# A change to a kernel

A Trainium2 kernel in raw Bass. Each change is traced through the code before it is run; then its result is given, and at the end why.

## The inputs

The reference program's inputs, by name, type and shape:

~~~text
x: float32 [2, 512, 1024]
ctx_4096: float32 [2, 1024, 1024]
L0_attn_Wqkv: float32 [1024, 768]
L0_attn_bqkv: float32 [768]
L0_attn_Wo: float32 [256, 1024]
L0_attn_bo: float32 [1024]
L0_xattn_x1_scale: float32 [1]
L0_xattn_x1_zp: float32 [1]
L0_xattn_x2_scale: float32 [1]
L0_xattn_x2_zp: float32 [1]
L0_ffn_c1_w: float32 [16, 1024]
L0_ffn_c2_w: float32 [3584, 16]
L0_ffn_w1: float32 [3584, 1024]
L0_ffn_w2t: float32 [3584, 1024]
~~~

## The kernel

This version passes the check below. Parts that the changes do not touch are left out, as marked.

~~~python
from contextlib import ExitStack
import concourse.bass as bass
from concourse import mybir
P = 128
F32 = mybir.dt.float32
F32R = mybir.dt.float32r
BF16 = mybir.dt.bfloat16
ALU = mybir.AluOpType
ACT = mybir.ActivationFunctionType
AX = mybir.AxisListType
KB = 1024
BANK = 512
U1_BANK = 4
RING = 6
EPS = 1e-5
# ... lines 16 to 20 left out
def job_order():
    both = lambda kind, a: [(kind, a, 0), (kind, a, 1)]
    jobs = both("T1", 0) + both("T1", 1) + both("T1", 2) + [("V", 0, 0)] + both("T1", 3) + [("V", 0, 1)]
    jobs += [("Q", 0, 0), ("Q", 0, 1)] + both("T1", 4) + [("Q", 0, 2)] + both("T1", 5)
    jobs += [("Q", 0, 3)] + both("T1", 6) + both("T1", 7)
    jobs += [("S", 0, i) for i in range(4)]
# ... lines 27 to 38 stand in the diff
    for t in range(2, 6):
        jobs += both("T3", t)
    jobs += [("U", 0)] + both("T3", 6) + both("T3", 7)
    return jobs
# ... lines 43 to 56 left out
def nth(*job):
    return JOBS.index(job)
# ... lines 59 to 62 left out
def nth_chain(rnd, t):
    return next(n for n, (r, first, count) in enumerate(CHAINS) if r == rnd and first <= t < first + count)
def decoder_layer(nc, x_in, ctx_in, wqkv, bqk, bv, wo, bo, s1, z1, s2, z2, c1, c2, w1, w2, out):
    D = x_in.shape[2]
    NT = x_in.shape[0]
    NB = 2
    TB = NT // NB
    KD = D // P
    HD = wqkv.shape[3]
    DC = HD // P
# ... lines 73 to 78 left out
    SB = TB * P
    SCALE = 1.0 / 16.0
    assert (D, NT, HD, GH, SB, HD ** 0.5) == (1024, 8, 256, BANK // 2, BANK, 1 / SCALE)
    base = (nc.sbuf_base + 31) // 32 * 32
    def at(name, kb, shape, dt):
        t = nc.alloc_sbuf_tensor_at(name, shape, dt, offset=base + int(kb * KB))
        size = 2 if dt == BF16 else 4
        for d in shape[1:]:
            size *= d
        assert base + int(kb * KB) + size <= nc.sbuf_usable_end, name
        return t
# ... lines 90 to 95 left out
    q_hi, q_lo, k_hi, k_lo, v_hi, v_lo = (
        [at(f"{n}{b}", 144 + 24 * b + 4 * i, [P, TB, HD] if n[0] == "v" else [P, DC, SB], F32R) for b in range(NB)]
        for i, n in enumerate(("q_hi", "q_lo", "k_hi", "k_lo", "v_hi", "v_lo")))
    xn = at("xn", 192, [P, 2, D], F32)
    ctx_raw = at("ctx_raw", 48, [P, 2, D], F32)
    ctx_slot = [ctx_raw[:, 0, :], ctx_raw[:, 1, :], xn[:, 0, :], xn[:, 1, :]]
    probs = at("probs", 56, [P, TB, SB], F32)
# ... lines 103 to 115 stand in the diff
    q1T = at("q1T", 160, [P, 2, KD, P], BF16)
    xn3 = [at(f"xn3_{i}", kb, [P, D], F32) for i, kb in enumerate((112, 116, 144, 148))]
    c1_raw = at("c1_raw", 120, [P, KD, RANK], F32)
    c1_cut = at("c1_cut", 121, [P, KD, SLOTS, RANK], F32R)
    H = KD // 2
    T_hi = {n: at(f"T{n}_hi", 96 + 16 * i, [P, H, SB], F32R) for i, n in enumerate((1, 2, 4))}
# ... lines 122 to 156 left out
    eps, eps_root, uncentre = (consts[:, i:i + 1] for i in range(3))
    order = small("order", [P, BLK], BF16)
    stats = small("stats", [P, NT, 12], F32)
    sdev = small("sdev", [P, NT], F32)
    mv = small("mv", [P, NT, 2], F32)
    rstd = small("rstd", [P, NT], F32)
    nmr = small("nmr", [P, NT], F32)
    qp = small("qp", [P, 4], F32)
    qd = small("qd", [P, 8], F32)
    inv1, inv2, s12, d1, d2, cs, rb_mul, rb_add = (qd[:, i:i + 1] for i in range(8))
    smax = small("smax", [P, NT], F32)
    nbias = small("nbias", [P, NT], F32)
    qmul = small("qmul", [P, NT], F32)
    qadd = small("qadd", [P, NT], F32)
    psum_row = small("psum_row", [P, NT], F32)
    q1_sum = small("q1_sum", [P, NT], F32)
    pinv = small("pinv", [P, NT], F32)
# ... lines 174 to 183 stand in the diff
            return ctx.enter_context(nc.semaphore(name))
        x_loaded = [sem(f"x_loaded{t}") for t in range(NT)]
        W_loaded = [[sem(f"W_loaded{i}_{h}") for h in range(2)] for i in range(3)]
# ... lines 187 to 199 left out
        qp_ready = sem("qp_ready")
        mm_done = sem("mm_done")
        hi_done = sem("hi_done")
# ... lines 203 to 208 stand in the diff
        normed = sem("normed")
        vbias_added = sem("vbias_added")
        W_hi_done = sem("W_hi_done")
        V_hi_done = sem("V_hi_done")
        W_lo_done = sem("W_lo_done")
        bo_added = sem("bo_added")
# ... lines 215 to 217 left out
        Wo_lo_done = sem("Wo_lo_done")
        ctx_scaled = sem("ctx_scaled")
        ctx_rounded = sem("ctx_rounded")
        q2_done = sem("q2_done")
        q1_rounded = sem("q1_rounded")
        q1_done = sem("q1_done")
        q1T_done = sem("q1T_done")
# ... lines 225 to 231 stand in the diff
        corr_added = sem("corr_added")
        c1_done = sem("c1_done")
        u1_done = sem("u1_done")
# ... lines 235 to 252 left out
        h_hi_done = sem("h_hi_done")
        h_lo_done = sem("h_lo_done")
        unit_done = sem("unit_done")
# ... lines 256 to 261 stand in the diff
        NU = 2 * NT
        PAIRS = NT // 2
        def cuts_before(g):
# ... lines 265 to 297 left out
        def _(sp):
# ... lines 299 to 309 left out
            for dst, src in ((bqk_s[:, :], bqk), (bv_b[:, :], bv.partition_broadcast(P)),
                             (bo_b[:, :], bo.partition_broadcast(P))):
                sp.dma_start(dst, src).then_inc(bias_loaded, 16)
# ... lines 313 to 317 left out
            sp.wait_ge(mm_done, nth("T1", 7, 1) + 1)
            for i in range(NB * KD):
                if i >= 4:
                    sp.wait_ge(q2_done, i - 3)
                sp.dma_start(ctx_slot[i % 4], ctx_in[i]).then_inc(ctx_loaded[i % 4], 16)
            def load_r(g, i):
                r, a = divmod(i, 2)
                sp.dma_start(raws[i][:, :, :].rearrange("p k m -> p (k m)"),
                             w1[g * GJ + r][:, a * BANK:(a + 1) * BANK]).then_inc(r_loaded[i], 16)
# ... lines 327 to 331 left out
            sp.wait_ge(mm_done, nth("O", 1, 1) + 1)
# ... lines 333 to 336 left out
            sp.wait_ge(mm_done, nth("WO", 7, 1) + 1)
# ... lines 338 to 366 left out
        def _(pool):
# ... lines 368 to 371 left out
            for n, i in enumerate(W_ORDER):
                for h in range(2):
# ... lines 374 to 377 left out
                    k = slice(h * KD // 2, (h + 1) * KD // 2)
                    nc.gpsimd.tensor_tensor(W_lo[:, i, k, :], W_raw[:, i, k, :], W_hi[:, i, k, :].bitcast(F32),
                                            ALU.subtract).then_inc(W_lo_done, 1)
            pool.wait_ge(bias_loaded, 48)
# ... lines 382 to 404 stand in the diff
                                        ALU.subtract).then_inc(Wo_lo_done, 1)
# ... lines 406 to 422 stand in the diff
                           allow_small_or_imprecise_dtypes=True).then_inc(order_ready, 1)
            def lo_A(g, i, raw, hi, lo):
                pool.wait_ge(A_hi_done, cuts_before(g) + (i + 1))
                nc.gpsimd.tensor_tensor(lo[:, :, :], raw[:, :, :], hi[:, :, :].bitcast(F32), ALU.subtract).then_inc(A_lo_done, 1)
            def lo_w2(g, j):
                pool.wait_ge(w2_hi_done, g * GJ + (j + 1))
                nc.gpsimd.tensor_tensor(w2_lo[:, j, :], w2_raw[:, j, :], w2_hi[:, j, :].bitcast(F32), ALU.subtract).then_inc(w2_lo_done, 1)
            def plain_lo(g, i):
                lo_A(g, i, raws[i], (slot0, slot1, slot2, cut_tmp)[i], (lo_A11, lo_r12, lo_r21, lo_r22)[i])
            steps = [0]
            def T_step(dst, a, b, op, half):
                k = slice(2 * half, 2 * half + 2)
                a, b = (v[:, k, :].bitcast(F32) for v in (a, b))
                nc.gpsimd.tensor_tensor(dst[:, k, :], a, b, op).then_inc(T_summing, 1)
# ... lines 437 to 448 left out
            def sum_T3(half):
                T_step(T3_part, B22[0], B12[0], ALU.subtract, half)
                T_step(T3_part, T3_part, B22[1], ALU.add, half)
                T_step(T_raw[3], T3_part, B12[1], ALU.subtract, half)
            def lo_T(n, half):
                pool.wait_ge(T_hi_done, 2 * (1, 2, 4, 3).index(n) + half + 1)
# ... lines 455 to 462 stand in the diff
            pool.wait_ge(mm_done, nth("XA", NT - 1, 1) + 1)
            sum_T1(0)
            sum_T1(1)
# ... lines 466 to 485 left out
            def combine(g, n, dst, a, b, op):
                nc.gpsimd.tensor_tensor(dst[:, :, :], a[:, :, :], b[:, :, :], op).then_inc(comb_done, 1)
# ... lines 488 to 504 left out
                lo_A(g, 6, r22, slot0, lo_r22)
        @block.scalar
        def _(act):
# ... lines 508 to 516 stand in the diff
                    act.wait_ge(mm_done, nth("T1", t - 2, 1) + 1)
                if rnd == 1 and t < 2:
# ... lines 519 to 527 stand in the diff
                                     scale=mul[:, t:t + 1]).then_inc(normed, 1)
            def hi_T(rnd, t, h):
                job = ("T1" if rnd == 0 else "T3", t, h)
                act.wait_ge(mm_done, nth(*job) + 1)
                nc.scalar.activation(
                    xT_hi[t // TB][:, 4 * h:4 * h + 4, (t % TB) * P:(t % TB + 1) * P],
                    job_bank(*job)[:, :].rearrange("p (k m) -> p k m", k=4), ACT.Copy).then_inc(hi_done, 1)
            def hi_W(i, h):
                act.wait_ge(W_loaded[i][h], 16)
                k = slice(h * KD // 2, (h + 1) * KD // 2)
                nc.scalar.activation(W_hi[:, i, k, :], W_raw[:, i, k, :], ACT.Copy).then_inc(W_hi_done, 1)
            def hi_Q(b, c):
                act.wait_ge(mm_done, nth("Q", b, c) + 1)
# ... lines 541 to 544 left out
                dst = (q_hi if c < DC else k_hi)[b]
                nc.scalar.activation(dst[:, c % DC, :], job_bank("Q", b, c)[:, :], ACT.Identity,
                                     bias=bqk_s[:, c:c + 1], scale=1.0).then_inc(hi_done, 1)
            def hi_V(b, i):
                act.wait_ge(vbias_added, 2 * b + i + 1)
                if (b, i) == (0, 0):
                    for s, pv in enumerate(value_halves(0, 0)):
                        last = nc.scalar.activation(v_hi[0][:, s, :], pv, ACT.Copy)
                    last.then_inc(hi_done, 1)
                    return
                nc.scalar.activation(v_hi[b][:, 2 * i:2 * i + 2, :],
                                     job_bank("V", b, i)[:, :].rearrange("p (t d) -> p t d", t=2),
                                     ACT.Copy).then_inc(hi_done, 1)
            def exp(b, i):
                n = b * TB + i
                act.wait_ge(nbias_ready, n + 1)
                if b == 0 and i == 0:
                    act.wait_ge(mm_done, nth("V", 0, 1) + 1)
                if b == 1:
                    act.wait_ge(mm_done, nth("PT", 0, i) + 1)
                nc.scalar.activation(probs[:, i, :], job_bank("S", b, i)[:, :], ACT.Exp, bias=nbias[:, n:n + 1],
                                     scale=SCALE, accum_out=psum_row[:, n:n + 1]).then_inc(exp_done, 1)
            def hi_PT(b, i):
                act.wait_ge(mm_done, nth("PT", b, i) + 1)
                nc.scalar.activation(pT_hi[:, :, i * P:(i + 1) * P],
                                     job_bank("PT", b, i)[:, :].rearrange("p (k m) -> p k m", k=TB),
# ... lines 571 to 577 stand in the diff
                                     scale=inv2).then_inc(ctx_scaled, 1)
            def copy_q1T(t):
                act.wait_ge(q1T_done, t + 1)
                if t >= 2:
                    act.wait_ge(mm_done, nth("XA", t - 2, 1) + 1)
                nc.scalar.activation(q1T[:, t % 2, :, :], q1T_bank.rearrange("p (k m) -> p k m", k=KD),
                                     ACT.Copy).then_inc(q1T_copied, 1)
            def centre_q1(t):
# ... lines 586 to 592 stand in the diff
                                     accum_out=q1_sum[:, t:t + 1]).then_inc(q1_done, 1)
            def hi_A(g, i, src, slot):
                nc.scalar.activation(slot[:, :, :], src[:, :, :], ACT.Copy).then_inc(A_hi_done, 1)
            def plain_hi(g, i):
                if i == 0:
                    if g == 0:
                        act.wait_ge(mm_done, nth("O", 1, 1) + 1)
# ... lines 600 to 603 left out
            def hi_w2(g, j):
                act.wait_ge(w2_loaded[j], g * 16 + 16)
                if isinstance(g, int) and g == 0:
                    act.wait_ge(mm_done, nth("XA", NT - 1, 1) + 1)
                nc.scalar.activation(w2_hi[:, j, :], w2_raw[:, j, :], ACT.Copy).then_inc(w2_hi_done, 1)
            def hi_T_sum(n, half):
                act.wait_ge(T_summing, {1: 3, 2: 8, 4: 12, 3: 17}[n] + {1: 3, 2: 2, 4: 2, 3: 3}[n] * half)
                k = slice(2 * half, 2 * half + 2)
                nc.scalar.activation(T_hi[n][:, k, :], T_raw[n][:, k, :], ACT.Copy).then_inc(T_hi_done, 1)
            def copy_p1(g):
                act.wait_ge(prod_done, fast(g, 4, 0))
                nc.scalar.activation(p1, bank[0][:, :], ACT.Copy).then_inc(p1_copied, 1)
            def hi_u(b):
                if b == 0:
                    act.wait_ge(mm_done, nth("U", 0) + 1)
                else:
                    act.wait_ge(u1_done, 1)
                nc.scalar.activation(u_stack[:, b * SB:(b + 1) * SB], u_bank[b][:, :], ACT.Copy).then_inc(u_hi_done, 1)
# ... lines 622 to 628 left out
            def both(f, *a):
                f(*a, 0)
                f(*a, 1)
# ... lines 632 to 666 left out
            for i in range(4):
                scale_ctx(i)
            for c in range(4):
                hi_Q(1, c)
                scale_ctx(2 * c + 4)
                scale_ctx(2 * c + 5)
# ... lines 673 to 681 stand in the diff
            nc.scalar.activation(Wo_hi[:, :, :], Wo_raw[:, :, :], ACT.Copy).then_inc(Wo_hi_done, 1)
# ... lines 683 to 695 stand in the diff
            centre_q1(0)
            norm(1, 2)
            centre_q1(1)
            copy_q1T(0)
            norm(1, 3)
            centre_q1(2)
            copy_q1T(1)
            centre_q1(3)
            roots(1, 4)
            copy_q1T(2)
# ... lines 706 to 741 stand in the diff
            plain_hi(0, 2)
            plain_hi(0, 3)
            hi_w2(0, 0)
# ... lines 745 to 783 left out
        def _(dve):
            chained = [0]
            def link(ins, off=0):
                chained[0] += 1
                ins.then_inc(vec, 1)
                dve.wait_ge(vec, chained[0] + off)
            def free(ins):
                ins.then_inc(bank_free, 1)
            def stats_of(t, kind=None):
                for n in range(2):
                    if kind:
                        dve.wait_ge(bank_free, nth(kind, t, n) + 1)
# ... lines 796 to 818 stand in the diff
                    job = ("T1" if rnd == 0 else "T3", t, h)
                    dve.wait_ge(hi_done, nth_hi(*job) + 1)
                    k, m = slice(4 * h, 4 * h + 4), slice((t % TB) * P, (t % TB + 1) * P)
                    free(nc.vector.tensor_tensor(
                        xT_lo[t // TB][:, k, m], job_bank(*job)[:, :].rearrange("p (k m) -> p k m", k=4),
                        xT_hi[t // TB][:, k, m].bitcast(F32), ALU.subtract))
            def lo_Q(b, c):
                dve.wait_ge(hi_done, nth_hi("Q", b, c) + 1)
# ... lines 827 to 830 left out
            def lo_V(b, i):
                dve.wait_ge(mm_done, nth("V", b, i) + 1)
                if (b, i) == (0, 0):
# ... lines 834 to 836 left out
                    dve.wait_ge(hi_done, nth_hi("V", 0, 0) + 1)
# ... lines 838 to 842 left out
                nc.vector.tensor_tensor(
                    pv, pv, bv_b[:, :].rearrange("p (o d) -> p o d", o=1).to_broadcast([P, 2, HD]),
                    ALU.add).then_inc(vbias_added, 1)
                dve.wait_ge(hi_done, nth_hi("V", b, i) + 1)
                free(nc.vector.tensor_tensor(v_lo[b][:, 2 * i:2 * i + 2, :], pv,
                                             v_hi[b][:, 2 * i:2 * i + 2, :].bitcast(F32), ALU.subtract))
            def maxima(b):
                for i in range(TB):
                    n = b * TB + i
                    dve.wait_ge(mm_done, nth("S", b, i) + 1)
                    link(nc.vector.reduce_max(smax[:, n:n + 1], job_bank("S", b, i)[:, :], AX.X))
                    nc.vector.tensor_scalar(nbias[:, n:n + 1], smax[:, n:n + 1], -SCALE, None,
                                            ALU.mult).then_inc(nbias_ready, 1)
# ... lines 856 to 860 left out
            def lo_PT(b, i):
                dve.wait_ge(hi_done, nth_hi("PT", b, i) + 1)
                m = slice(i * P, (i + 1) * P)
                free(nc.vector.tensor_tensor(pT_lo[:, :, m],
                                             job_bank("PT", b, i)[:, :].rearrange("p (k m) -> p k m", k=TB),
# ... lines 866 to 880 stand in the diff
                nc.vector.tensor_scalar(r, r, QMAX, ROUND, ALU.min, ALU.add).then_inc(ctx_rounded, 1)
            def round_q1(t):
                r = xn[:, t % 2, :]
                dve.wait_ge(normed, NT + t + 1)
                nc.vector.tensor_scalar(r, r, QMAX, ROUND, ALU.min, ALU.add).then_inc(q1_rounded, 1)
            def copy_CB(b):
                for n in range(2):
                    dve.wait_ge(mm_done, nth("CB", b, n) + 1)
                    free(nc.vector.tensor_scalar(corr[:, b, n * BANK:(n + 1) * BANK], job_bank("CB", b, n)[:, :],
                                                 cs, None, ALU.mult))
            def row_biases():
                dve.wait_ge(q1_done, NT)
                nc.vector.tensor_scalar(rowbias[:, :], q1_sum[:, :], rb_mul, rb_add, ALU.mult,
# ... lines 894 to 904 stand in the diff
                    quarter = slice(32 * q, 32 * q + 32)
                    lo = u_stack[quarter, b * SB:(b + 1) * SB]
                    ins = nc.vector.tensor_tensor(lo, u_bank[b][quarter, :], lo.bitcast(F32), ALU.subtract)
                    if q == 3 and b == 0:
                        free(ins)
                    else:
                        ins.then_inc(u_stacked, 1)
            def cut_c2(g, off=0):
# ... lines 913 to 915 left out
                nc.vector.tensor_tensor(c2_stack[half, :], c2_raw[half, :], c2_stack[half, :].bitcast(F32),
                                        ALU.subtract).then_inc(c2_done, 1)
# ... lines 918 to 931 left out
            def lo_h(g, r, b):
                dve.wait_ge(h_hi_done, g * 4 + (c_order(g).index((r, b)) + 1))
                s = slice(b * SB, (b + 1) * SB)
                nc.vector.scalar_tensor_tensor(h_lo[:, r, s], bank[c_bank(g, r, b)][:, :], 0.0,
                                               h_hi[:, r, s].bitcast(F32), ALU.max, ALU.subtract).then_inc(h_lo_done, 1)
            def add_sum(dst, src, part):
                return nc.vector.tensor_tensor(dst, bank[src][:, :], part, ALU.add).then_inc(sum_done, 1)
# ... lines 939 to 961 left out
            def make_c21(g):
                dve.wait_ge(hid_done, g * 4 + 4)
                add_sum(bank[0][:, :], 0, u7)
            def add_unit(g, p):
                t, n = tile_order(g)[p // 2], p % 2
                c = slice(n * BANK, (n + 1) * BANK)
                dve.wait_ge(unit_done, g * NU + (p + 1))
# ... lines 969 to 975 stand in the diff
                    nc.vector.tensor_tensor(x[:, t, c], bank[unit_banks(g)[p]][:, :], x[:, t, c],
                                            ALU.add).then_inc(unit_added, 1)
            nc.vector.memset(eps, 4 * EPS).then_inc(eps_ready, 1)
            nc.vector.memset(uncentre, -(ROUND + CENTRE)).then_inc(uncentre_ready, 1)
            def first_stats(*tiles):
# ... lines 981 to 1018 left out
            nc.vector.scalar_tensor_tensor(rb_add, rb_mul, float(D), d1, ALU.mult, ALU.mult).then_inc(qp_ready, 1)
# ... lines 1020 to 1023 left out
            for i in range(4):
                round_ctx(i)
            for c in range(4):
                lo_Q(1, c)
                round_ctx(2 * c + 4)
                round_ctx(2 * c + 5)
# ... lines 1030 to 1056 stand in the diff
            round_q1(0)
# ... lines 1058 to 1108 stand in the diff
            lo_T(2, 6)
            lo_T(2, 7)
            dve.wait_ge(q1T_done, NT)
            nc.vector.tensor_scalar(floor_b[:, :], id_f[:, :], FLOOR, None, ALU.mult).then_inc(floor_ready, 1)
# ... lines 1113 to 1169 left out
        def _(pe):
            def take_bank(*job):
                n = nth(*job)
                if n >= RING:
                    pe.wait_ge(bank_free, n - RING + 1)
            def made(*job):
                pe.wait_ge(bank_free, nth(*job) + 1)
            def split_mm(dst, pairs, between=lambda n: None, open_ended=False):
                for n, ((ah, al), (bh, bl)) in enumerate(pairs):
                    between(n)
                    nc.tensor.matmul(dst, ah, bh, start=n == 0, stop=False)
                    nc.tensor.matmul(dst, ah, bl, start=False, stop=False)
# ... lines 1182 to 1188 stand in the diff
                    for k in range(4):
                        c = slice((4 * h + k) * P, (4 * h + k + 1) * P)
                        src = xn3[t % 4][:, c] if rnd == 2 else xn[:, t % 2, c]
                        last = nc.tensor.transpose(job_bank(*job)[:, k * P:(k + 1) * P], src, id_f[:, :])
                    last.then_inc(mm_done, 1)
            def first_values(between):
                out = value_halves(0, 0)
                cols = [slice(s * P, (s + 1) * P) for s in range(2)]
                for s in range(2):
# ... lines 1198 to 1201 left out
                    pe.wait_ge(hi_done, nth_hi("T1", s, 1) + 1)
# ... lines 1203 to 1218 left out
                last.then_inc(mm_done, 1)
            def project_qk(b, c):
                take_bank("Q", b, c)
                if b == 0:
                    pe.wait_ge(W_lo_done, 2 * W_ORDER.index(c // DC) + 2)
                m = slice((c % DC) * P, (c % DC + 1) * P)
                split_mm(job_bank("Q", b, c)[:, :],
                         [((W_hi[:, c // DC, k, m], W_lo[:, c // DC, k, m]), (xT_hi[b][:, k, :], xT_lo[b][:, k, :]))
                          for k in range(KD)]).then_inc(mm_done, 1)
            def project_v(b, i, halfway=lambda: None):
# ... lines 1229 to 1242 left out
                last.then_inc(mm_done, 1)
            def scores(b, i):
# ... lines 1245 to 1248 left out
                split_mm(job_bank("S", b, i)[:, :],
                         [((q_hi[b][:, c, m], q_lo[b][:, c, m]), (k_hi[b][:, c, :], k_lo[b][:, c, :]))
                          for c in range(DC)]).then_inc(mm_done, 1)
            def transpose_probs(b, i):
# ... lines 1253 to 1257 left out
                last.then_inc(mm_done, 1)
            def mix_values(b, c):
# ... lines 1260 to 1263 left out
                split_mm(job_bank("O", b, c)[:, :],
                         [((v_hi[b][:, k, m], v_lo[b][:, k, m]), (pT_hi[:, k, :], pT_lo[:, k, :]))
                          for k in range(TB)]).then_inc(mm_done, 1)
            def project_out(t):
                if t == 0:
                    pe.wait_ge(Wo_lo_done, 1)
                if t % TB == 0:
                    made("O", t // TB, 1)
                m = slice((t % TB) * P, (t % TB + 1) * P)
                for n in range(2):
# ... lines 1274 to 1287 stand in the diff
                if t > 0:
                    pe.wait_ge(q1T_copied, t)
                for k in range(KD):
# ... lines 1291 to 1293 left out
            def quantised_product(t, halfway=lambda: None):
                pe.wait_ge(q1T_copied, t + 1)
                if t == 0:
                    pe.wait_ge(q2_done, KD)
                if t == TB:
                    pe.wait_ge(q2_done, 2 * KD)
                for n in range(2):
# ... lines 1301 to 1304 left out
                        last = nc.tensor.matmul(job_bank("XA", t, n)[:, :], q1T[:, t % 2, k, :],
                                                q2[t // TB][:, k, n * BANK:(n + 1) * BANK],
                                                start=k == 0, stop=k == KD - 1)
                    last.then_inc(mm_done, 1)
            def rank_projection(b, between=lambda n: None):
                if b == 0:
                    take_bank("U", 0)
                else:
                    pe.wait_ge(bank_free, last_in(U1_BANK) + 1)
# ... lines 1314 to 1322 left out
                last.then_inc(u1_done if b else mm_done, 1)
            def score_pair(g, n):
                if n == 0:
                    pe.wait_ge(c2_done, g + 1)
                if isinstance(g, int) and g == 0:
                    if n == 0:
                        pe.wait_ge(u_stacked, 1)
                        pe.wait_ge(bank_free, nth("U", 0) + 1)
# ... lines 1331 to 1356 left out
            def hidden_bank(g, b):
                if isinstance(g, int) and g == 0:
                    pe.wait_ge(bank_free, last_in(b) + 1)
# ... lines 1360 to 1362 left out
            def plain_hidden(g, r, b, between=lambda n: None):
                dst = bank[c_bank(g, r, b)][:, :]
# ... lines 1365 to 1370 left out
            def fast_hidden(g):
# ... lines 1372 to 1379 left out
                product(bank[2][:, :], slot1, lo_S1, (T_hi[1], T_lo[1]), True, True).then_inc(prod_done, 1)
# ... lines 1381 to 1383 left out
                product(bank[1][:, :], slot2, cut_tmp, (T_hi[2], T_lo[2]), True, True).then_inc(prod_done, 1)
# ... lines 1385 to 1391 left out
                product(bank[3][:, :], slot1, lo_r21, (T_hi[3], T_lo[3]), True, True).then_inc(prod_done, 1)
# ... lines 1393 to 1401 left out
            def take_unit_bank(g, p):
                banks = unit_banks(g)
# ... lines 1404 to 1415 left out
            def outputs(g, last_group=False):
                for p in range(NU):
# ... lines 1418 to 1423 left out
                    dst = bank[unit_banks(g)[p]][:, :]
# ... lines 1425 to 1458 left out
            for i in range(TB):
                scores(1, i)
            mix_values(0, 0)
# ... lines 1462 to 1480 stand in the diff
            transpose_norm(2, 0)
            transpose_norm(2, 1)
            quantised_product(7)
# ... lines 1484 to 1513 left out
def kernel(x, ctx_4096, L0_attn_Wqkv, L0_attn_bqkv, L0_attn_Wo, L0_attn_bo, L0_xattn_x1_scale, L0_xattn_x1_zp,
# ... lines 1515 to 1518 left out
    x, ctx = np.asarray(x), np.asarray(ctx_4096)
    wqkv, bqkv = np.asarray(L0_attn_Wqkv), np.asarray(L0_attn_bqkv)
    B, S, D = x.shape
    HD = D // 4
# ... lines 1523 to 1547 left out
~~~

## The check

Each version is built for the chip and then run in the instruction-level simulator with its race detector on. The run must end, and the outputs must be finite and agree with the reference within bounds. A version can fail by a data race, a semaphore race, a deadlock, NaN or inf, wrong values, a read of memory that it has not written, or a refusal by the build. The simulator fills memory that was never written with NaN and refuses most reads of bytes that still belong to an earlier tile. The race detector takes semaphore waits and drains, with what follows from them, as order. Queue order serves between TensorE's matmuls and transposes, except in the row-tile case below; on another engine it does not order a compute instruction's write after an earlier compute instruction's read, whatever the distance. It also counts as data races, when nothing orders them, two engines on one PSUM bank and 32-partition quadrant, reads included; two matmuls from different row tiles of one tiling mode into one bank and quadrant; and two Pool instructions in which different Q7 cores both read or both write the same 16 partitions, the cores being counted from each operand's start partition. A wait on an engine's compute instruction covers its earlier compute instructions. Most reads of SBUF or PSUM bytes last written under another tensor's name are refused, padding included.

## Change 1, to the kernel above

~~~diff
--- before.py
+++ after.py
@@ -27,12 +27,8 @@
     jobs += [("Q", 1, c) for c in range(4)] + both("V", 1)
     jobs += [("PT", 0, i) for i in range(4)] + [("S", 1, i) for i in range(4)] + both("O", 0)
     jobs += [("PT", 1, i) for i in range(4)]
-    for t in range(4):
-        jobs += both("WO", t)
-    jobs += both("O", 1) + both("CB", 0)
-    for t in range(4, 8):
-        jobs += both("WO", t)
-    jobs += both("CB", 1)
+    jobs += both("WO", 0) + both("WO", 1) + both("WO", 2) + both("O", 1) + both("WO", 3) + both("CB", 0)
+    jobs += both("WO", 4) + both("WO", 5) + both("CB", 1) + both("WO", 6) + both("WO", 7)
     for t in range(7):
         jobs += both("XA", t)
     jobs += both("T3", 0) + both("T3", 1) + both("XA", 7)
@@ -103,13 +99,13 @@
     q2 = [at("q2_0", 32, [P, KD, D], BF16), at("q2_1", 96, [P, KD, D], BF16)]
     pT_hi = at("pT_hi", 64, [P, TB, SB], F32R)
     pT_lo = at("pT_lo", 72, [P, TB, SB], F32R)
-    oT_hi = at("oT_hi", 80, [P, DC, SB], F32R)
-    oT_lo = at("oT_lo", 84, [P, DC, SB], F32R)
+    oT_hi = [at(f"oT_hi{b}", kb, [P, DC, SB], F32R) for b, kb in enumerate((80, 56))]
+    oT_lo = [at(f"oT_lo{b}", kb, [P, DC, SB], F32R) for b, kb in enumerate((84, 60))]
     Wo_raw = at("Wo_raw", 88, [P, DC, D], F32)
     Wo_hi = at("Wo_hi", 112, [P, DC, D], F32R)
     Wo_lo = at("Wo_lo", 120, [P, DC, D], F32R)
-    pairs = at("pairs", 136, [P, KD // 2, D], BF16)
-    q2_sum = at("q2_sum", 88, [P, NB, D], F32R)
+    q2_sum = [at(f"q2_sum{b}", kb, [P, D], F32R) for b, kb in enumerate((200, 88))]
+    spread = at("spread", 152, [P, 2, D], BF16)
     ones_r = at("ones_r", 204, [P, P], F32R)
     corr = at("corr", 128, [P, NB, D], F32)
     q1 = at("q1", 136, [P, 4, D], BF16)
@@ -174,10 +170,14 @@
     rowbias = small("rowbias", [P, NT], F32)
     bmax = small("bmax", [P, BANK // BLK], F32)
     cmax = small("cmax", [P, BANK // BLK], F32)
+    mean32 = {1: smax, 2: nbias}
+    var = {1: bmax, 2: cmax}
     with ExitStack() as ctx:
-        bank = [ctx.enter_context(nc.psum_tensor(f"bank{i}", [P, BANK], F32)) for i in range(8)]
+        banks = ctx.enter_context(nc.psum_tensor("bank", [P, 8 * BANK], F32))
+        bank = [banks[:, i * BANK:(i + 1) * BANK] for i in range(8)]
         score_bank = [bank[6], bank[7]]
         rinv, newt, root, rstd_ps, nmr_ps = (score_bank[0][:, i * NT:(i + 1) * NT] for i in range(5))
+        row_sum = {rnd: score_bank[0][:, (4 + rnd) * NT:(5 + rnd) * NT] for rnd in (1, 2)}
         u_bank = [bank[nth("U", 0) % RING], bank[U1_BANK]]
         q1T_bank = bank[7][:, :].bitcast(BF16)
         def sem(name):
@@ -203,6 +203,9 @@
         bank_free = sem("bank_free")
         vec = sem("vec")
         mv_done = sem("mv_done")
+        mean_ready = sem("mean_ready")
+        var_done = sem("var_done")
+        normed3 = sem("normed3")
         eps_ready = sem("eps_ready")
         sdev_ready = sem("sdev_ready")
         rstd_ready = sem("rstd_ready")
@@ -225,7 +228,6 @@
         q1T_copied = sem("q1T_copied")
         uncentre_ready = sem("uncentre_ready")
         ones_r_ready = sem("ones_r_ready")
-        pairs_added = sem("pairs_added")
         summing = sem("summing")
         q2_summed = sem("q2_summed")
         rowbias_ready = sem("rowbias_ready")
@@ -256,6 +258,14 @@
         unit_added = sem("unit_added")
         def job_bank(*job):
             return bank[nth(*job) % RING]
+        def job_pair(kind, a):
+            n = nth(kind, a, 0) % RING
+            assert n % 2 == 0 and nth(kind, a, 1) == nth(kind, a, 0) + 1
+            return banks[:, n * BANK:(n + 2) * BANK]
+        def on_act(rnd, t):
+            return rnd == 2 or rnd == 1 and t < TB
+        def nth_var(rnd, t):
+            return t if rnd == 1 else TB + t
         def value_halves(b, i):
             first, second = (bank[7], job_bank("V", b, i)) if (b, i) == (0, 0) else 2 * (job_bank("V", b, i),)
             return first[:, 0:HD], second[:, HD:2 * HD]
@@ -382,23 +392,16 @@
             for t in range(NT):
                 pool.wait_ge(normed, t + 1)
                 nc.gpsimd.tensor_tensor(x[:, t, :], x[:, t, :], bo_b[:, :], ALU.add).then_inc(bo_added, 1)
-            def sum_q2(b):
-                s = q2_sum[:, b, :]
-                if b == 0:
-                    pool.wait_ge(pairs_added, 1)
-                    pool.wait_ge(Wo_lo_done, 1)
-                    tiles = [pairs[:, i, :] for i in range(KD // 2)]
+            def add_q2(b, i):
+                if i == 1:
+                    if b == 0:
+                        pool.wait_ge(bo_added, NT)
+                    pool.wait_ge(q2_done, KD * (b + 1))
                 else:
-                    pool.wait_ge(q2_done, 2 * KD)
-                    tiles = [q2[b][:, i, :] for i in range(KD)]
-                add = tiles[0]
-                for i in range(1, len(tiles)):
-                    if i == len(tiles) - 1:
-                        nc.gpsimd.tensor_tensor(s, add, tiles[i], ALU.add).then_inc(q2_summed, 1)
-                    else:
-                        nc.gpsimd.tensor_tensor(s, add, tiles[i], ALU.add).then_inc(summing, 1)
-                        pool.wait_ge(summing, i + (KD // 2 - 2 if b else 0))
-                        add = s.bitcast(F32)
+                    pool.wait_ge(summing, b * (KD - 2) + i - 1)
+                add = q2_sum[b][:, :].bitcast(F32) if i > 1 else q2[b][:, 0, :]
+                nc.gpsimd.tensor_tensor(q2_sum[b][:, :], add, q2[b][:, i, :],
+                                        ALU.add).then_inc(q2_summed if i == KD - 1 else summing, 1)
             def cut_Wo():
                 pool.wait_ge(Wo_hi_done, 1)
                 nc.gpsimd.tensor_tensor(Wo_lo[:, :, :], Wo_raw[:, :, :], Wo_hi[:, :, :].bitcast(F32),
@@ -406,17 +409,30 @@
             for i in range(NB * KD):
                 pool.wait_ge(ctx_rounded, i + 1)
                 if i == KD:
+                    add_q2(0, 1)
+                    add_q2(0, 2)
                     pool.wait_ge(mm_done, nth("Q", 1, 3) + 1)
                 nc.gpsimd.tensor_scalar(q2[i // KD][:, i % KD, :], ctx_slot[i % 4], -(ROUND + CENTRE), 1.0,
                                         ALU.add, ALU.mult).then_inc(q2_done, 1)
-                if i == NB * KD - 3:
-                    cut_Wo()
-                    sum_q2(0)
-            sum_q2(1)
+                if i == KD + 3:
+                    add_q2(0, 3)
+            add_q2(0, 4)
+            add_q2(0, 5)
+            cut_Wo()
+            add_q2(0, 6)
+            add_q2(0, 7)
+            for i in range(1, KD):
+                add_q2(1, i)
             def add_corr(t):
                 pool.wait_ge(normed, NT + t + 1)
                 pool.wait_ge(bank_free, nth("CB", t // TB, 1) + 1)
                 nc.gpsimd.tensor_tensor(x[:, t, :], x[:, t, :], corr[:, t // TB, :], ALU.add).then_inc(corr_added, 1)
+            def norm3(t):
+                pool.wait_ge(rstd_ready, nth_chain(2, t) + 1)
+                if t >= 4:
+                    pool.wait_ge(mm_done, nth("T3", t - 4, 1) + 1)
+                nc.gpsimd.tensor_scalar(xn3[t % 4][:, :], x[:, t, :], rstd[:, t:t + 1], nmr[:, t:t + 1], ALU.mult,
+                                        ALU.add).then_inc(normed3, 1)
             for t in range(NT):
                 add_corr(t)
             nc.gpsimd.iota(order[:, :], pattern=[[-1, BLK]], base=BLK, channel_multiplier=0,
@@ -455,8 +471,14 @@
                 k = slice(2 * half, 2 * half + 2)
                 nc.gpsimd.tensor_tensor(T_lo[n][:, k, :], T_raw[n][:, k, :], T_hi[n][:, k, :].bitcast(F32),
                                         ALU.subtract).then_inc(T_lo_done, 1)
-            for i in range(4):
-                plain_lo(0, i)
+            for t in range(6):
+                norm3(t)
+            plain_lo(0, 0)
+            plain_lo(0, 1)
+            norm3(6)
+            norm3(7)
+            plain_lo(0, 2)
+            plain_lo(0, 3)
             lo_w2(0, 0)
             lo_w2(0, 1)
             pool.wait_ge(bank_free, NJ)
@@ -508,9 +530,19 @@
             def roots(rnd, t):
                 n = nth_chain(rnd, t)
                 s = slice(t, t + CHAINS[n][2])
-                act.wait_ge(mv_done, rnd * NT + s.stop)
-                nc.scalar.activation(sdev[:, s], mv[:, s, 1], ACT.Sqrt, bias=eps,
+                if on_act(rnd, t):
+                    act.wait_ge(var_done, nth_var(rnd, s.stop - 1) + 1)
+                else:
+                    act.wait_ge(mv_done, s.stop if rnd == 0 else NT + s.stop - TB)
+                nc.scalar.activation(sdev[:, s], var[rnd][:, s] if on_act(rnd, t) else mv[:, s, 1], ACT.Sqrt, bias=eps,
                                      scale=4.0).then_inc(sdev_ready, 1)
+            def variance(rnd, t):
+                n = nth_var(rnd, t)
+                act.wait_ge(mean_ready, n + 1)
+                if n >= 2:
+                    act.wait_ge(var_done, n - 1)
+                nc.scalar.activation(spread[:, n % 2, :], x[:, t, :], ACT.Square, bias=mean32[rnd][:, t:t + 1],
+                                     scale=1.0 / 32.0, accum_out=var[rnd][:, t:t + 1]).then_inc(var_done, 1)
             def norm(rnd, t):
                 act.wait_ge(rstd_ready, nth_chain(rnd, t) + 1)
                 if rnd == 0 and t >= 2:
@@ -519,9 +551,7 @@
                     act.wait_ge(q2_done, 2 * KD - 1 + t)
                 if rnd == 1 and t >= 2:
                     act.wait_ge(q1_done, t - 1)
-                if rnd == 2 and t >= 4:
-                    act.wait_ge(mm_done, nth("T3", t - 4, 1) + 1)
-                dst = xn3[t % 4][:, :] if rnd == 2 else xn[:, t % 2, :]
+                dst = xn[:, t % 2, :]
                 mul, add = (qmul, qadd) if rnd == 1 else (rstd, nmr)
                 func = ACT.Relu if rnd == 1 else ACT.Identity
                 nc.scalar.activation(dst, x[:, t, :], func, bias=add[:, t:t + 1],
@@ -571,7 +601,7 @@
                                      ACT.Copy).then_inc(hi_done, 1)
             def hi_O(b, c):
                 act.wait_ge(mm_done, nth("O", b, c) + 1)
-                nc.scalar.activation(oT_hi[:, c, :], job_bank("O", b, c)[:, :], ACT.Copy).then_inc(hi_done, 1)
+                nc.scalar.activation(oT_hi[b][:, c, :], job_bank("O", b, c)[:, :], ACT.Copy).then_inc(hi_done, 1)
             def scale_ctx(i):
                 act.wait_ge(ctx_loaded[i % 4], 16 * (i // 4 + 1))
                 nc.scalar.activation(ctx_slot[i % 4], ctx_slot[i % 4], ACT.Relu, bias=qp[:, 3:4],
@@ -586,7 +616,6 @@
                 act.wait_ge(q1_rounded, t + 1)
                 if t == 0:
                     act.wait_ge(uncentre_ready, 1)
-                    act.wait_ge(q2_summed, 1)
                 if t >= 4:
                     act.wait_ge(q1T_done, t - 3)
                 nc.scalar.activation(q1[:, t % 4, :], xn[:, t % 2, :], ACT.Identity, bias=uncentre, scale=1.0,
@@ -673,9 +702,11 @@
             hi_V(1, 0)
             scale_ctx(12)
             scale_ctx(13)
+            scale_ctx(14)
             hi_V(1, 1)
             act.wait_ge(mm_done, nth("V", 1, 1) + 1)
             act.dma_start(Wo_raw[:, :, :], wo).then_inc(Wo_loaded, 16)
+            scale_ctx(15)
             for i in range(TB):
                 hi_PT(0, i)
             act.wait_ge(Wo_loaded, 16)
@@ -683,13 +714,15 @@
             for i in range(TB):
                 exp(1, i)
             hi_O(0, 0)
-            scale_ctx(14)
             hi_O(0, 1)
-            scale_ctx(15)
             for i in range(TB):
                 hi_PT(1, i)
+            variance(1, 0)
+            variance(1, 1)
+            variance(1, 2)
             hi_O(1, 0)
             hi_O(1, 1)
+            variance(1, 3)
             roots(1, 0)
             norm(1, 0)
             norm(1, 1)
@@ -706,36 +739,36 @@
             norm(1, 4)
             norm(1, 5)
             centre_q1(4)
+            copy_q1T(3)
             roots(1, 6)
-            copy_q1T(3)
             centre_q1(5)
             norm(1, 6)
+            variance(2, 0)
+            copy_q1T(4)
             norm(1, 7)
-            copy_q1T(4)
             centre_q1(6)
+            variance(2, 1)
             copy_q1T(5)
             centre_q1(7)
+            variance(2, 2)
             copy_q1T(6)
+            variance(2, 3)
             roots(2, 0)
-            norm(2, 0)
-            norm(2, 1)
-            norm(2, 2)
             copy_q1T(7)
+            variance(2, 4)
+            variance(2, 5)
             roots(2, 4)
             both(hi_T, 2, 0)
             both(hi_T, 2, 1)
-            norm(2, 3)
-            norm(2, 4)
-            norm(2, 5)
             plain_hi(0, 0)
             plain_hi(0, 1)
+            variance(2, 6)
             both(hi_T, 2, 2)
             both(hi_T, 2, 3)
+            variance(2, 7)
+            roots(2, 6)
             both(hi_T, 2, 4)
             both(hi_T, 2, 5)
-            roots(2, 6)
-            norm(2, 6)
-            norm(2, 7)
             hi_u(0)
             both(hi_T, 2, 6)
             both(hi_T, 2, 7)
@@ -796,23 +829,29 @@
                     ins = nc.vector.bn_stats(stats[:, t, 6 * n:6 * n + 6], x[:, t, n * BANK:(n + 1) * BANK])
                 link(ins)
                 nc.vector.bn_aggr(mv[:, t, :], stats[:, t, :]).then_inc(mv_done, 1)
+            def mean_of(rnd, kind, t):
+                dve.wait_ge(bank_free, nth(kind, t, 1) + 1)
+                nc.vector.tensor_scalar(mean32[rnd][:, t:t + 1], row_sum[rnd][:, t:t + 1], -1.0 / (32 * D), None,
+                                        ALU.mult).then_inc(mean_ready, 1)
             def norm_scale(rnd, t):
                 n = nth_chain(rnd, t)
                 s = slice(t, t + CHAINS[n][2])
-                mean, var = mv[:, s, 0], mv[:, s, 1]
+                mean, minus, variances = mv[:, s, 0], -1.0, mv[:, s, 1]
+                if on_act(rnd, t):
+                    mean, minus, variances = mean32[rnd][:, s], 32.0, var[rnd][:, s]
                 dve.wait_ge(sdev_ready, n + 1)
                 link(nc.vector.reciprocal(rinv[:, s], sdev[:, s]))
-                link(nc.vector.scalar_tensor_tensor(newt[:, s], var, EPS, rinv[:, s], ALU.add, ALU.mult))
+                link(nc.vector.scalar_tensor_tensor(newt[:, s], variances, EPS, rinv[:, s], ALU.add, ALU.mult))
                 link(nc.vector.scalar_tensor_tensor(root[:, s], sdev[:, s], 0.25, newt[:, s], ALU.mult, ALU.add))
                 link(nc.vector.reciprocal(rstd_ps[:, s], root[:, s]))
                 if rnd == 1:
                     nc.vector.tensor_scalar(qmul[:, s], rstd_ps[:, s], inv1, None, ALU.mult)
-                    link(nc.vector.scalar_tensor_tensor(nmr_ps[:, s], mean, -1.0, rstd_ps[:, s], ALU.mult, ALU.mult))
+                    link(nc.vector.scalar_tensor_tensor(nmr_ps[:, s], mean, minus, rstd_ps[:, s], ALU.mult, ALU.mult))
                     nc.vector.tensor_scalar(qadd[:, s], nmr_ps[:, s], inv1, qp[:, 1:2], ALU.mult,
                                             ALU.add).then_inc(rstd_ready, 1)
                 else:
                     nc.vector.reciprocal(rstd[:, s], root[:, s])
-                    nc.vector.scalar_tensor_tensor(nmr[:, s], mean, -1.0, rstd_ps[:, s], ALU.mult,
+                    nc.vector.scalar_tensor_tensor(nmr[:, s], mean, minus, rstd_ps[:, s], ALU.mult,
                                                    ALU.mult).then_inc(rstd_ready, 1)
             def lo_T(rnd, t, halves=(0, 1)):
                 for h in halves:
@@ -866,15 +905,18 @@
                                              pT_hi[:, :, m].bitcast(F32), ALU.subtract))
             def lo_O(b, c):
                 dve.wait_ge(hi_done, nth_hi("O", b, c) + 1)
-                free(nc.vector.tensor_tensor(oT_lo[:, c, :], job_bank("O", b, c)[:, :],
-                                             oT_hi[:, c, :].bitcast(F32), ALU.subtract))
+                free(nc.vector.tensor_tensor(oT_lo[b][:, c, :], job_bank("O", b, c)[:, :],
+                                             oT_hi[b][:, c, :].bitcast(F32), ALU.subtract))
             def add_WO(t):
                 dve.wait_ge(bo_added, t + 1)
-                for n in range(2):
-                    dve.wait_ge(mm_done, nth("WO", t, n) + 1)
-                    c = slice(n * BANK, (n + 1) * BANK)
-                    free(nc.vector.scalar_tensor_tensor(x[:, t, c], job_bank("WO", t, n)[:, :], pinv[:, t:t + 1],
-                                                        x[:, t, c], ALU.mult, ALU.add))
+                dve.wait_ge(mm_done, nth("WO", t, 1) + 1)
+                if on_act(1, t):
+                    nc.vector.scalar_tensor_tensor(x[:, t, :], job_pair("WO", t), pinv[:, t:t + 1], x[:, t, :], ALU.mult,
+                                                   ALU.add, accum_out=row_sum[1][:, t:t + 1]).then_inc(bank_free, 2)
+                    mean_of(1, "WO", t)
+                else:
+                    nc.vector.scalar_tensor_tensor(x[:, t, :], job_pair("WO", t), pinv[:, t:t + 1], x[:, t, :], ALU.mult,
+                                                   ALU.add).then_inc(bank_free, 2)
             def round_ctx(i):
                 r = ctx_slot[i % 4]
                 dve.wait_ge(ctx_scaled, i + 1)
@@ -894,11 +936,10 @@
                                         ALU.add).then_inc(rowbias_ready, 1)
             def add_XA(t):
                 dve.wait_ge(corr_added, t + 1)
-                for n in range(2):
-                    c = slice(n * BANK, (n + 1) * BANK)
-                    dve.wait_ge(mm_done, nth("XA", t, n) + 1)
-                    free(nc.vector.scalar_tensor_tensor(x[:, t, c], job_bank("XA", t, n)[:, :], s12, x[:, t, c],
-                                                        ALU.mult, ALU.add))
+                dve.wait_ge(mm_done, nth("XA", t, 1) + 1)
+                nc.vector.scalar_tensor_tensor(x[:, t, :], job_pair("XA", t), s12, x[:, t, :], ALU.mult, ALU.add,
+                                               accum_out=row_sum[2][:, t:t + 1]).then_inc(bank_free, 2)
+                mean_of(2, "XA", t)
             def lo_u(b):
                 dve.wait_ge(u_hi_done, b + 1)
                 for q in (1, 3):
@@ -969,7 +1010,7 @@
                 if isinstance(g, int) and g == 0:
                     if p == 0:
                         dve.wait_ge(rowbias_ready, 1)
-                        dve.wait_ge(normed, 3 * NT)
+                        dve.wait_ge(normed3, NT)
                     nc.vector.scalar_tensor_tensor(x[:, t, c], bank[unit_banks(g)[p]][:, :], rowbias[:, t:t + 1],
                                                    x[:, t, c], ALU.add, ALU.add).then_inc(unit_added, 1)
                 else:
@@ -1030,27 +1071,24 @@
             lo_V(1, 0)
             round_ctx(12)
             round_ctx(13)
+            round_ctx(14)
             lo_V(1, 1)
+            round_ctx(15)
             nc.vector.tensor_scalar(ones_r[:, :], id_f[:, :], 0.0, 1.0, ALU.mult, ALU.add).then_inc(ones_r_ready, 1)
             for i in range(TB):
                 lo_PT(0, i)
             maxima(1)
-            dve.wait_ge(q2_done, KD)
-            nc.vector.tensor_tensor(pairs[:, :, :], q2[0][:, 0:KD // 2, :], q2[0][:, KD // 2:KD, :],
-                                    ALU.add).then_inc(pairs_added, 1)
             inverse_sums(1)
             lo_O(0, 0)
             lo_O(0, 1)
             for i in range(TB):
                 lo_PT(1, i)
-            round_ctx(14)
-            round_ctx(15)
-            for t in range(TB):
-                add_WO(t)
-                if t == TB - 1:
-                    lo_O(1, 0)
-                    lo_O(1, 1)
-                stats_of(t, "WO")
+            add_WO(0)
+            add_WO(1)
+            add_WO(2)
+            lo_O(1, 0)
+            lo_O(1, 1)
+            add_WO(3)
             copy_CB(0)
             norm_scale(1, 0)
             add_WO(4)
@@ -1058,51 +1096,43 @@
             stats_of(4, "WO")
             round_q1(1)
             add_WO(5)
+            copy_CB(1)
+            round_q1(2)
             add_WO(6)
-            round_q1(2)
             stats_of(5, "WO")
+            norm_scale(1, 4)
             round_q1(3)
             add_WO(7)
-            copy_CB(1)
-            norm_scale(1, 4)
             stats_of(6, "WO")
             round_q1(4)
+            add_XA(0)
             stats_of(7, "WO")
+            norm_scale(1, 6)
             round_q1(5)
-            norm_scale(1, 6)
-            add_XA(0)
             add_XA(1)
             round_q1(6)
-            stats_of(0, "XA")
             add_XA(2)
             round_q1(7)
-            stats_of(1, "XA")
-            stats_of(2, "XA")
             dve.wait_ge(c1_loaded, 16)
             wide = c1_raw[:, :, :].rearrange("p k (o r) -> p k o r", o=1)
             link(nc.vector.tensor_copy(c1_cut[:, :, :, :], wide.to_broadcast([P, KD, SLOTS, RANK])))
-            add_XA(3)
-            stats_of(3, "XA")
             odd = c1_cut[:, :, :, :].rearrange("p k (a s) r -> p k a s r", s=2)[:, :, :, 1, :]
             nc.vector.tensor_tensor(odd, wide.to_broadcast([P, KD, SLOTS // 2, RANK]), odd.bitcast(F32),
                                     ALU.subtract).then_inc(c1_done, 1)
-            add_XA(4)
+            add_XA(3)
             row_biases()
             norm_scale(2, 0)
-            stats_of(4, "XA")
+            add_XA(4)
             add_XA(5)
-            stats_of(5, "XA")
-            add_XA(6)
             norm_scale(2, 4)
-            stats_of(6, "XA")
             lo_T(2, 0)
             lo_T(2, 1)
+            add_XA(6)
             add_XA(7)
             lo_T(2, 2)
             lo_T(2, 3)
-            stats_of(7, "XA")
+            norm_scale(2, 6)
             lo_T(2, 4)
-            norm_scale(2, 6)
             lo_T(2, 5)
             lo_u(0)
             cut_c2(0)
@@ -1182,7 +1212,10 @@
                     last = nc.tensor.matmul(dst, al, bh, start=False, stop=n == len(pairs) - 1 and not open_ended)
                 return last
             def transpose_norm(rnd, t):
-                pe.wait_ge(normed, rnd * NT + t + 1)
+                if rnd == 2:
+                    pe.wait_ge(normed3, t + 1)
+                else:
+                    pe.wait_ge(normed, t + 1)
                 for h in range(2):
                     job = ("T1" if rnd == 0 else "T3", t, h)
                     take_bank(*job)
@@ -1274,14 +1307,14 @@
                     take_bank("WO", t, n)
                     c = slice(n * BANK, (n + 1) * BANK)
                     split_mm(job_bank("WO", t, n)[:, :],
-                             [((oT_hi[:, d, m], oT_lo[:, d, m]), (Wo_hi[:, d, c], Wo_lo[:, d, c]))
+                             [((oT_hi[t // TB][:, d, m], oT_lo[t // TB][:, d, m]), (Wo_hi[:, d, c], Wo_lo[:, d, c]))
                               for d in range(DC)]).then_inc(mm_done, 1)
             def column_sums(b):
                 pe.wait_ge(ones_r_ready, 1)
                 pe.wait_ge(q2_summed, b + 1)
                 for n in range(2):
                     take_bank("CB", b, n)
-                    nc.tensor.matmul(job_bank("CB", b, n)[:, :], ones_r[:, :], q2_sum[:, b, n * BANK:(n + 1) * BANK],
+                    nc.tensor.matmul(job_bank("CB", b, n)[:, :], ones_r[:, :], q2_sum[b][:, n * BANK:(n + 1) * BANK],
                                      start=True, stop=True).then_inc(mm_done, 1)
             def transpose_q1(t):
                 pe.wait_ge(q1_done, t + 1)
@@ -1462,19 +1495,21 @@
             mix_values(0, 1)
             for i in range(TB):
                 transpose_probs(1, i)
-            for t in range(TB):
-                project_out(t)
+            project_out(0)
+            project_out(1)
+            project_out(2)
             mix_values(1, 0)
             mix_values(1, 1)
+            project_out(3)
             column_sums(0)
             project_out(4)
             project_out(5)
+            column_sums(1)
             project_out(6)
             pe.wait_ge(id_b_ready, 1)
             transpose_q1(0)
             project_out(7)
             transpose_q1(1)
-            column_sums(1)
             for t in range(6):
                 quantised_product(t, lambda: transpose_q1(t + 2))
             quantised_product(6)
~~~

### Trace

1. Hunks in order.
 - `job_order`: O(1) moves before WO(3), and CB(1) before WO(6).
 - Buffers: `oT_hi/oT_lo` are split per batch (80/84 and 56/60 KiB), `q2_sum` is split (200 and 88), `spread` is new at 152, and `pairs` is removed.
 - PSUM: one tensor `banks` with eight views, `row_sum` in bank 6. `mean32` reuses `smax`/`nbias`, and `var` reuses `bmax`/`cmax`.
 - Semaphores: `mean_ready`, `var_done`, `normed3` in; `pairs_added` out.
 - Helpers: `job_pair`, `on_act`, `nth_var`.
 - Pool: `add_q2` replaces `sum_q2`; `norm3` is added.
 - ACT: `variance` in, `norm(2, ..)` out, ctx scaling moved, the `q2_summed` wait dropped from `centre_q1`.
 - DVE: `mean_of`, two-bank `add_WO`/`add_XA`, reordered calls.
 - PE: `normed3` wait, new `oT`/`q2_sum` indexing, reordered calls.

2. Job numbers, counted by hand. T1/V/Q of batch 0 and T1 up to tile 7 take 0 to 21. Then S0 22-25, Q1 26-29, V1 30-31, PT0 32-35, S1 36-39, O0 40-41, PT1 42-45. WO0 46-47, WO1 48-49, WO2 50-51, O1 52-53, WO3 54-55, CB0 56-57, WO4 58-59, WO5 60-61, CB1 62-63, WO6 64-65, WO7 66-67. XA0 to XA6 are 68 to 81, T3(0) 82-83, T3(1) 84-85, XA7 86-87, T3(2) 88-89. Every WO and XA pair starts even, so `assert n % 2 == 0` in `job_pair` holds, and no pair wraps past bank 5.

3. Does `q2_sum[1]` at 88 overwrite `Wo_raw` while Pool's `cut_Wo` still reads it? The wait on `Wo_lo_done` is gone, and queue order does not cover a write after a read. After `cut_Wo` come `add_q2(0, 6)` and `add_q2(0, 7)`. The latter waits `summing` >= 6, an increment made by `add_q2(0, 6)`, which follows `cut_Wo`. That wait covers the earlier Pool instruction. ACT's read of `Wo_raw` is covered by `Wo_hi_done`. For batch 1, `add_q2(1, 2)` waits 6+2-1 = 7, against six increments of batch 0 plus one; `add_q2(1, 7)` waits 12, exactly 6+6. The counts agree.

4. `q2_sum[0]` at 200: the previous owner of 200-204 stands in left-out lines. The new wait `pool.wait_ge(bo_added, NT)` orders the write after all eight reads of `bo_b`, so it fits a `bo_b` placed there; nothing printed contradicts it.

5. `oT_hi[1]`/`oT_lo[1]` at 56-64 lie over `probs`. `hi_O(1, 0)` waits for O(1,0), which PE issues after `transpose_probs(1, i)`, so the last reads of `probs` are complete. Loads released after O(1,1) have addresses in left-out lines and are not judged. `spread` at 152 covers `k_hi0`, last read by S(0,3), job 25, long before `variance(1, 0)`.

6. Do the moved ctx steps deadlock? `scale_ctx(14)` needs load 14, which needs `q2_done` >= 11, thus ctx_rounded 11. `round_ctx(10)` belongs to the c = 3 trip, earlier on DVE. Q2 number 8 needs Q(1,3), also earlier on PE. `scale_ctx(15)` needs `q2_done` >= 12, thus `round_ctx(11)`. No cycle.

7. `variance`: the scale 1/32 and bias -sum/(32·1024) give (x-mean)/32, whose square summed over 1024 columns is the variance. The coefficient 32.0 in `norm_scale` turns `mean32` into minus the mean. The `mean_ready` order is 1-4 for round 1, then 5-12 for round 2, matching `nth_var`.

8. `bank_free` is one counter, so `take_bank` is sound only if DVE frees banks in job order. Through the WO part DVE runs WO0, WO1, WO2, O1, WO3, CB0, WO4, WO5, CB1, WO6, WO7: the count reaches 68 in job order. `add_XA(0)` to `add_XA(5)` bring it to 80. `mean_of(1, "WO", 3)` waits 56 and `mean_of(2, "XA", 5)` waits 80, each the value just reached.

9. Next on DVE the diff gives `norm_scale(2, 4)`, `lo_T(2, 0)`, `lo_T(2, 1)`, `add_XA(6)`, `add_XA(7)`. The removed `+`/`-` lines confirm that `add_XA(6)` used to stand before `lo_T(2, 0)`. XA6 is jobs 80-81, while T3(0) and T3(1) are 82-85. Can `lo_T` start without XA6 freed? T3(0,0), n = 82, waits 77; T3(1,1), n = 85, waits 80. Both are met by XA5, and `norm3(0)`, `norm3(1)` need only chain (2, 0). So there is no deadlock; `lo_T` adds four increments and the count becomes 84 with XA6 still unread.

10. What does XA7 then wait for? XA(7,0) is n = 86, bank 86 % 6 = 2; `take_bank` asks `bank_free` >= 81. XA(7,1) is n = 87, bank 3, asks 82. XA6 sits in 80 % 6 = 2 and 81 % 6 = 3. Counts 81 and 82 are now made by `lo_T(2, 0)`, both before `add_XA(6)` on DVE. The claim itself for XA is in left-out lines 1301-1304, but any wait of this form has that gap.

11. Could another wait order PE's write to bank 2 after DVE's read `job_pair("XA", 6)`? `quantised_product(7)` waits `q1T_copied` >= 8 from `copy_q1T(7)`. Before it ACT has `variance(2, 3)` and `roots(2, 0)`, which depend on XA3 at most. `transpose_norm(2, 1)` waits `normed3` >= 2, also chain (2, 0). `variance(2, 6)` comes later on ACT. No printed wait reaches `add_XA(6)`.

12. A second effect needs no left-out line. After `add_XA(6)`, `mean_of(2, "XA", 6)` waits `bank_free` >= 82. The count is already 84 before `add_XA(6)` finishes, so the wait passes at once. `tensor_scalar` then reads `row_sum[2][:, 6:7]`, the accumulator output of the instruction just in front, with nothing ordering it. The Trainium skill's VectorE page states that DRAIN does not make a same-engine read-after-write safe. This is a race on every schedule. At `add_XA(7)` the counter is 86 before and 88 after, and the wait asks 88: tile 7 is sound.

13. Later Pool and ACT steps: `norm3(4)` waits T3(0,1), `norm3(6)` waits T3(2,1), both ahead of their need. `roots(2, 6)` follows `hi_T(2, 3)`; T3(3,1), n = 91, asks 86, reached by `add_XA(6)`. No hang stands in the way.

14. Weighing: the moved `add_XA(6)` breaks the job order of `bank_free`. Certain is the unordered `row_sum` read for tile 6; beside it, PE may overwrite banks 2 and 3 with XA7 while XA6 is unread. All `bank_free` increments come from DVE in one order, so the finding is a data race rather than a semaphore race. Wrong values would follow from it. The forecast is a data race.

Verdict before the run: it fails with a data race (chance of passing: 4 in 100).

### Result

The version deadlocked.

~~~text
DeadlockException: Deadlock detected!
simulate(): machine quiescent with 16 timeline(s) still parked — deadlock:
  core 0 I-1430: parked on SemWait { wait: SyncWait { sync_type: semaphore, id: 144, ant_name: Some("sdev_ready"), wait_mode: sem_ge_imm, wait_value: Some(6), wait_reg: None }, receive_overhead_ns: 7 }
  core 0 I-219: parked on SemWait { wait: SyncWait { sync_type: semaphore, id: 160, ant_name: Some("q1_done"), wait_mode: sem_ge_imm, wait_value: Some(8), wait_reg: None }, receive_overhead_ns: 0 }
  core 0 I-2998: parked on SemWait { wait: SyncWait { sync_type: semaphore, id: 160, ant_name: Some("q1_done"), wait_mode: sem_ge_imm, wait_value: Some(4), wait_reg: None }, receive_overhead_ns: 12 }
  core 0 I-436: parked on SemWait { wait: SyncWait { sync_type: semaphore, id: 146, ant_name: Some("normed"), wait_mode: sem_ge_imm, wait_value: Some(13), wait_reg: None }, receive_overhead_ns: 8 }
[cut]
~~~

## Trying a fix

The list is cut and does not show ACT. DVE's `norm_scale(1, 4)` waits `sdev_ready` >= 6, which `roots(1, 4)` makes. On ACT `centre_q1(3)` stands before that call and waits `q1_rounded` >= 4 from `round_q1(3)`, which change 1 put behind `norm_scale(1, 4)`. That closes the cycle. PE's `transpose_q1(3)` waits `q1_done` >= 4 and Pool's `add_corr(4)` waits `normed` >= 13 as followers; `q1_done` >= 8 likely belongs to a left-out wait. The repair must put `round_q1(3)` first; doing so on DVE leaves ACT's order alone. Chain (1, 6) is consistent. The moved `add_XA(6)` is another order slip: steps 10 and 12 hold, and it must free jobs 80 and 81 before `lo_T(2, 0)` frees 82 and 83.

~~~diff
--- before.py
+++ after.py
@@ -1101,6 +1101,6 @@
             add_WO(6)
             stats_of(5, "WO")
+            round_q1(3)
             norm_scale(1, 4)
-            round_q1(3)
             add_WO(7)
             stats_of(6, "WO")
@@ -1126,7 +1126,7 @@
             add_XA(5)
             norm_scale(2, 4)
+            add_XA(6)
             lo_T(2, 0)
             lo_T(2, 1)
-            add_XA(6)
             add_XA(7)
             lo_T(2, 2)
~~~

`round_q1(3)` needs only `norm(1, 3)`, so `centre_q1(3)` and `roots(1, 4)` can follow. `add_XA(6)` raises `bank_free` from 80 to 82, so its `mean_of` wait is exact and XA7 waits for the right reads. XA6 itself asks for 75 and 76, already reached, so the move closes no cycle. Left are the left-out addresses, such as those under `spread`, `q2_sum` and `oT_hi`, and later faults that the deadlock hid. Chance of passing: 80 in 100.

The patched version passed the check.

The run confirms that the program now ends and passes; the patched version was not run on a chip. The swap on DVE cures the deadlock. The `add_XA(6)` hunk was not run alone, so its need rests on the code. Given up are the earlier places of `norm_scale(1, 4)` and `lo_T(2, 0)`. Moving `roots(1, 4)` before `centre_q1(3)` on ACT would also break the cycle, so "The repair must put `round_q1(3)` first" is too strong. "XA6 itself asks for 75 and 76" rests on left-out lines.

## Why change 1 failed

The rule comes from the code: an engine passes its own waits in program order, so two waits that each stand ahead of the other's increment never end. Before the change, DVE ran `norm_scale(1, 4)` after both `round_q1(3)` and `add_WO(7)`, so ACT could pass `centre_q1(3)` and reach its root.

A chip would hang too. The Trainium skill's page on hangs lists unsatisfiable semaphore waits as a cause, and neither engine can step past its wait.

The trace in hindsight. Step 8 has the job order right, but its "the count reaches 68" is false in this run: DVE stops with `add_WO(6)` freed, at 66. It follows only `bank_free` and leaves out the `norm_scale` and `round_q1` calls in between. Step 6 tested deadlock for the ctx steps alone. Step 13's "No hang stands in the way" was therefore asserted without setting DVE's new order beside ACT's `centre_q1(3)`, `roots(1, 4)`, although the diff prints `norm_scale(1, 4)` directly above `round_q1(3)`.

The fault of steps 9 to 12 follows from the code, but it lies after the deadlock on DVE, so no run reached it or reported a race. Step 12's "on every schedule" and step 14's forecast of a data race are false for that reason. The patched version does not have this fault: there XA6 is freed in job order.

To carry over. When a change reorders calls on one engine, write the new order beside the partner engine's order. For each wait or increment that moved, check that no chain of waits leads from a wait back to a call that stands behind it on its own engine.
